# A change to a kernel

A Trainium2 kernel in raw Bass. Each change is traced through the code before it is run; then its result is given, and at the end why.

## The inputs

From the reference program:

~~~python
kernel_name = 'mk_seq_preln_d2_jaxref_r8_26b24a'
~~~

The reference program's inputs, by name, type and shape:

~~~text
L0_attn_x: float32 [2, 1024, 128]
L0_attn_ln_scale: float32 [128]
L0_attn_ln_bias: float32 [128]
L0_attn_Wq: float32 [128, 1024]
L0_attn_Wkv: float32 [128, 512]
L0_attn_qn_scale: float32 [64]
L0_attn_qn_bias: float32 [64]
L0_attn_kn_scale: float32 [64]
L0_attn_kn_bias: float32 [64]
L0_attn_Wout: float32 [1024, 128]
L0_ffn_W1: float32 [8, 128, 512]
L0_ffn_b1: float32 [8, 512]
L0_ffn_W2: float32 [8, 512, 128]
L0_ffn_b2: float32 [8, 128]
L0_ffn_Wr: float32 [128, 8]
L0_ffn_br: float32 [8]
L0_ffn_gamma: float32 [128]
L0_ffn_beta: float32 [128]
L1_attn_key_in: float32 [256, 4, 128]
L1_attn_value_in: float32 [256, 4, 128]
L1_attn_ln_g: float32 [128]
L1_attn_ln_b: float32 [128]
L1_attn_Wu: float32 [256, 128]
L1_attn_bu: float32 [256]
L1_attn_Wv: float32 [256, 128]
L1_attn_bv: float32 [256]
L1_attn_Wb: float32 [128, 128]
L1_attn_bb: float32 [128]
L1_attn_qqw: float32 [128]
L1_attn_qqb: float32 [128]
L1_attn_qkw: float32 [128]
L1_attn_qkb: float32 [128]
L1_attn_lqw: float32 [128]
L1_attn_lqb: float32 [128]
L1_attn_lkw: float32 [128]
L1_attn_lkb: float32 [128]
L1_attn_Wo: float32 [128, 256]
L1_attn_bo: float32 [128]
L1_attn_w_rel: float32 [127]
L1_ffn_w_gate: int32 [384, 128]
L1_ffn_w_up: int32 [384, 128]
L1_ffn_w_down: int32 [128, 384]
~~~

## The kernel

This version passes the check below. Parts that the changes do not touch are left out, as marked.

~~~python
from contextlib import ExitStack
import numpy as np
import concourse.bass as bass
from concourse import mybir
F32 = mybir.dt.float32
F32R = mybir.dt.float32r
I32 = mybir.dt.int32
U32 = mybir.dt.uint32
ALU = mybir.AluOpType
ACT = mybir.ActivationFunctionType
AX_X = mybir.AxisListType.X
P = 128
BATCH, SEQ, DIM = 2, 1024, 128
TILES = SEQ // P
HEADS, GROUPS, DH = 16, 4, 64
INNER, KV = HEADS * DH, GROUPS * DH
NORMED = HEADS + GROUPS
# ... lines 18 to 20 left out
EH, S = 256, 128
# ... lines 22 to 28 left out
PAIRS = HEADS // 2 // GROUPS
QB = 2 * P
WIDE = PAIRS * QB
# ... lines 32 to 35 left out
V_AT, U_AT, K_AT, Q_AT = 0, KV, KV + INNER, 2 * KV + INNER
PROJ = Q_AT + INNER
LOG_EXP = 6
T = 4
CW = T * P
# ... lines 41 to 43 left out
W_UVB, W_O, W_GATE, W_UP, W_DOWN, W_TILES = 0, 5, 7, 10, 13, 16
def column(v):
    return v.rearrange("(p a) -> p a", a=1)
def row(v):
    return v.rearrange("(a n) -> a n", a=1)
def everywhere(v, parts=P):
    return v.partition_broadcast(parts)
def over_last(t, n):
    return t.unsqueeze(2).broadcast_to([t.shape[0], t.shape[1], n])
def over_mid(t, m):
    return t.unsqueeze(1).broadcast_to([t.shape[0], m, t.shape[1]])
def build(nc, a, turn, out):
    with ExitStack() as ctx:
        def sb(name, shape, dt=F32, where=ctx):
            return where.enter_context(nc.sbuf_tensor(name, shape, dt))
        def sem(name):
            return ctx.enter_context(nc.semaphore(name))
        psum = ctx.enter_context(nc.psum_tensor("psum", [P, 4096], F32))
# ... lines 62 to 64 left out
        wt = sb("wt", [P, W_TILES * P])
# ... lines 66 to 78 left out
        first_layer(nc, a, xv, x, ident, wt, psum, sb, sem, shared)
        rest(nc, a, x, ident, wt, psum, sb, sem, out, shared, turn)
def first_layer(nc, a, xv, x, ident, wt, psum, sb, sem, c):
    with ExitStack() as own:
        def mine(name, shape, dt=F32):
            return sb(name, shape, dt, own)
        wproj = mine("wproj", [P, PROJ])
        wmean = mine("wmean", [P, NORMED])
        wout = mine("wout", [P, HEADS // 2, DIM])
        vecs = mine("vecs", [P, 4, DH])
        cross = mine("cross", [P, 4, DH])
        shift = mine("shift", [P, 2, DH])
        firsts = mine("firsts", [P, 2, HEADS])
        aln_s = mine("aln_s", [P, 1])
        aln_b = mine("aln_b", [P, 1])
        qk_s = mine("qk_s", [P, 2])
        qk_o = mine("qk_o", [P, 2])
        stats = mine("stats1", [P, TILES, 6])
        mv = mine("mv1", [P, TILES, 2])
        st = mine("st", [P, BATCH, 3, TILES])
        hst = mine("hst", [P, 3, NORMED])
        eps = mine("eps", [P, 1])
        xnt = mine("xnt", [P, BATCH, SEQ])
        qh = mine("qh", [P, HEADS // 2, SEQ], F32R)
        ql = mine("ql", [P, HEADS // 2, SEQ], F32R)
        kh = mine("kh", [P, GROUPS, SEQ], F32R)
        kl = mine("kl", [P, GROUPS, SEQ], F32R)
# ... lines 106 to 112 stand in the diff
        work = space[:, TILES * UW:]
        acc = [work[:, i * UW:(i + 1) * UW].rearrange("p (h q) -> p h q", h=2) for i in range(2)]
        tail = work[:, 2 * UW:3 * UW].rearrange("p (h q) -> p h q", h=2)
        ot = work[:, 3 * UW:3 * UW + WIDE]
        rinv = work[:, 3 * UW + WIDE:4 * UW]
        at = 0
        spaces = []
        for size in (NORMED * DH, TURNED * P, TURNED * P, TURNED * P, NORMED * DH, NORMED * DH, W_TILES * P, (W_TILES - W_GATE) * P):
            spaces.append(space[:, at:at + size])
            at += size
        hsq, turns = spaces[0:2]
        qn = turns[:, 0:INNER].rearrange("p (h d) -> p h d", d=DH)
        kn = turns[:, INNER:].rearrange("p (g t d) -> p g t d", t=2, d=DH)
        t1 = [t.rearrange("p (h q) -> p h q", q=P) for t in spaces[2:4]]
        qk_raw = spaces[4:6]
        raw = spaces[6]
        rawi = spaces[7].bitcast(I32)
        folding = spaces[2][:, 0:INNER].rearrange("p (h d) -> p h d", d=DH)
# ... lines 131 to 134 left out
        vec_in = sem("vec_in")
        aln_in = sem("aln_in")
# ... lines 137 to 141 left out
        w_float = sem("w_float")
        w_turned = sem("w_turned")
        w_kept = sem("w_kept")
        dve_step = sem("dve_step")
# ... lines 146 to 148 left out
        root_made = sem("root_made")
        xn_made = sem("xn_made")
        xn_turned = sem("xn_turned")
        xnt_made = sem("xnt_made")
        w_centred = sem("w_centred")
        w_folded = sem("w_folded")
        shift_made = sem("shift_made")
        norm_projected = sem("norm_projected")
# ... lines 157 to 174 left out
        part_made = sem("part_made")
        max_made = sem("max_made")
# ... lines 177 to 182 left out
        out_kept = sem("out_kept")
        sums_made = sem("sums_made")
        log_made = sem("log_made")
        rinv_made = sem("rinv_made")
        fix_made = sem("fix_made")
        ot_made = sem("ot_made")
        y_made = sem("y_made")
        x_added = sem("x_added")
        small = [(c["gamma"][:, :], everywhere(a["L0_ffn_gamma"])), (c["beta"][:, :], everywhere(a["L0_ffn_beta"])),
                 (c["wr"][:, :], a["L0_ffn_Wr"]), (c["br"][:, :], row(a["L0_ffn_br"])),
                 (c["lng"][:, :], column(a["L1_attn_ln_g"])), (c["lnb"][:, :], column(a["L1_attn_ln_b"])),
                 (c["bo"][:, :], everywhere(a["L1_attn_bo"])),
                 (c["rel"][:, 0:1], everywhere(a["L1_attn_w_rel"][CHUNK - 1:CHUNK])),
                 (c["rel"][:, 1:2], everywhere(a["L1_attn_w_rel"][CHUNK - 2:CHUNK - 1])),
                 (c["rel"][:, 2:3], everywhere(a["L1_attn_w_rel"][CHUNK - 1:CHUNK]))]
        biases = [a["L1_attn_bu"][0:P], a["L1_attn_bu"][P:EH], a["L1_attn_bv"][0:P], a["L1_attn_bv"][P:EH], a["L1_attn_bb"]]
        small += [(c["uvb_bias"][:, e:e + 1], column(v)) for e, v in enumerate(biases)]
        small += [(c["qk_cols"][:, n:n + 1], column(a[f"L1_attn_{v}"])) for n, v in enumerate(("qqw", "qkw", "qqb", "qkb"))]
# ... lines 201 to 207 stand in the diff
        def rows(h):
            return slice(h * DH, (h + 1) * DH)
        def place(m):
            return divmod(m, GROUPS)
        def queries(t, m):
            at, g = place(m)
            return t[:, PAIRS * g:PAIRS * (g + 1), at * QB:(at + 1) * QB]
        block = own.enter_context(nc.Block())
        @block.sync
        def _(sp):
            sp.dma_start(x[:, 0], xv[0]).then_inc(x_in[0], 16)
# ... lines 219 to 228 stand in the diff
                sp.dma_start(dst, src).then_inc(shared_in, 16)
            for b in range(BATCH):
                for m in range(SLOTS):
                    n = SLOTS * b + m
                    at, g = place(m)
                    sp.wait_ge(low_made, TILES * b + 2 * at + 2)
                    for pair in range(4):
                        t, hp = divmod(pair, PAIRS)
                        sp.wait_ge(max_made, 4 * n + pair + 1)
                        for h in range(2):
                            sp.dma_start(ql[h * DH:h * DH + 1, PAIRS * g + hp, at * QB + t * P:at * QB + (t + 1) * P].bitcast(F32),
                                         nmx[n % 2][:, pair, h:h + 1], allow_slow_non_contiguous=True).then_inc(max_placed[n % 2], 16)
        @block.gpsimd
        def _(pool):
            pool.memset(ident[:, :], 0.0).then_inc(pool_step, 1)
            pool.memset(c["ones_square"][:, :], 1.0).then_inc(pool_step, 1)
            pool.wait_ge(pool_step, 1)
            pool.affine_select(out=ident[:, :], in_=ident[:, :], compare_op=ALU.not_equal, fill=1.0, base=0,
                               pattern=[[-1, P]], channel_multiplier=1).then_inc(ident_made, 1)
            pool.wait_ge(ident_made, 1)
            pool.memset(qk_s[:, 0:1], DH ** -0.5).then_inc(marks_made, 1)
# ... lines 250 to 252 left out
            for h in range(2):
                pool.memset(qk_s[h * DH:h * DH + 1, 1:2], 0.0).then_inc(marks_made, 1)
                pool.wait_ge(marks_made, 2 + 2 * h)
                pool.memset(qk_o[h * DH:h * DH + 1, 1:2], 1.0).then_inc(marks_made, 1)
                pool.wait_ge(marks_made, 3 + 2 * h)
            for b in range(BATCH):
                def high(j):
# ... lines 260 to 264 left out
                    pool.tensor_tensor(kl[:, :, at], t1[j % 2][:, HEADS // 2:, :], kh[:, :, at].bitcast(F32),
                                       ALU.subtract).then_inc(keys_low_made, 1)
# ... lines 267 to 275 left out
                for m in range(SLOTS):
                    n = SLOTS * b + m
                    to = acc[n % 2]
                    for u in range(1, ADDED + 1):
# ... lines 280 to 285 left out
                        pool.tensor_tensor(to, pt[0] if u == 1 else to, pt[u], ALU.add)\
                            .then_inc(pool_added, 1 if m < SLOTS - 1 or u < ADDED else 2)
                    if m < SLOTS - 1:
                        pool.wait_ge(pool_added, ADDS * n + ADDED)
                        pool.wait_ge(tail_made, 2 * (n + 1))
                        pool.tensor_tensor(to, to, tail, ALU.add).then_inc(pool_added, 1)
        @block.tensor
        def _(pe):
            def turn_x(b, to):
                pe.wait_ge(xn_made, b + 1)
                for j in range(TILES):
                    last = pe.transpose(to[:, j * P:(j + 1) * P], xn[b][:, j, :], ident[:, :])
                last.then_inc(xn_turned, 1)
            def turn_w(first, end, to):
                for t in range(first, end):
                    last = pe.transpose(to[:, (t - first) * P:(t - first + 1) * P], raw[:, t * P:(t + 1) * P], ident[:, :])
                last.then_inc(w_turned, 1)
            pe.wait_ge(ident_made, 1)
            turn_x(0, psum[:, 0:SEQ])
            for b in range(BATCH):
                def project(j, bank):
                    cols = slice(bank * 512, (bank + 1) * 512)
                    return pe.matmul(proj[:, cols], xnt[:, b, j * P:(j + 1) * P], wproj[:, cols], start=True, stop=True)
                def project_norms(j):
                    if b or j:
                        pe.wait_ge(hsq_made, TILES * b + j)
                    for bank in (3, 4):
# ... lines 313 to 318 stand in the diff
                        pe.wait_ge(v_made, TILES * b + j)
# ... lines 320 to 326 stand in the diff
                project_values(0)
                for j in range(TILES):
                    if j + 1 < TILES:
                        project_norms(j + 1)
                        project_values(j + 1)
                    pe.wait_ge(qn_made, TILES * b + j + 1)
                    if b or j:
                        pe.wait_ge(t1_made, TILES * b + j)
                    pe.wait_ge(twin_made, TILES * b + j + 1)
                    for h in range(TURNED):
                        last = pe.transpose(qnt[:, h * P:(h + 1) * P], turns[:, h * P:(h + 1) * P], ident[:, :])
# ... lines 338 to 350 stand in the diff
                    pair, half = divmod(k, 2)
                    t, hp = divmod(pair, PAIRS)
                    if k == 0 and m == 0:
# ... lines 354 to 363 stand in the diff
                def tile_scores(m, kt):
                    n = SLOTS * b + m
                    g = place(m)[1]
# ... lines 367 to 373 stand in the diff
                        pe.wait_ge(exp_made, 2 * (TILES * n + kt - 1))
                    keys = slice(kt * P, (kt + 1) * P)
                    for k, (key, query) in enumerate(((kh, qh), (kh, ql), (kl, qh))):
                        for h in range(2):
                            last = pe.matmul(key_scores[kt % 2][h].rearrange("p (a q) -> p a q", a=PAIRS), key[rows(h), g, keys],
                                             queries(query[rows(h)], m), start=(k == 0), stop=(k == 2))
                            if k == 2:
                                last.then_inc(key_scored, 1)
                def tile_values(m, kt):
                    n = SLOTS * b + m
                    pe.wait_ge(exp_made, 2 * (TILES * n + kt + 1))
                    if kt == 0 and n:
                        pe.wait_ge(out_kept, n)
                    for h in range(2):
                        last = pe.matmul(outp[rows(h), :], vb[:, place(m)[1], kt, :], pt[kt][:, h, :],
                                         start=(kt == 0), stop=(kt == TILES - 1))
                    last.then_inc(pv_made, 1)
                def add_up(m):
# ... lines 392 to 399 left out
                    for k, term in enumerate(terms):
                        for h in range(2):
                            last = pe.matmul(sums[rows(h), :], c["ones_square"][:, 0:DH], term[:, h, :],
                                             start=(k == 0), stop=(k == len(terms) - 1))
                    last.then_inc(sums_made, 1)
                def project_out(m):
                    n = SLOTS * b + m
                    g = place(m)[1]
                    pe.wait_ge(ot_made, n + 1)
                    pe.wait_ge(wout_in, 16)
                    for t in range(2):
                        for hp in range(PAIRS):
                            for s in range(2):
                                at = hp * QB + t * P + s * DH
                                last = pe.matmul(sums[rows(s), t * P:(t + 1) * P], ot[:, at:at + DH], wout[:, PAIRS * g + hp, :],
                                                 start=(hp == 0), stop=(hp == PAIRS - 1))
                    last.then_inc(y_made, 1)
                for ph in range(4 * SLOTS + LAG + 8):
                    m, k = divmod(ph, 4)
                    if m < SLOTS:
                        unit_scores(m, 2 * k)
                    m, k = divmod(ph - LAG, 4)
                    if 0 <= m < SLOTS:
                        tile_scores(m, 2 * k)
                        tile_scores(m, 2 * k + 1)
# ... lines 425 to 430 stand in the diff
                        tile_values(m, 2 * k + 1)
                    m, k = divmod(ph - LAG - 5, 4)
                    if 0 <= m < SLOTS and k == 0:
                        add_up(m)
                    if 0 <= m < SLOTS and k == 3:
# ... lines 436 to 441 stand in the diff
            act.dma_start(raw[:, W_O * P:W_GATE * P], a["L1_attn_Wo"]).then_inc(r_in, 16)
            act.dma_start(rawi[:, 0:HID1].rearrange("p (t d) -> p t d", t=HT), a["L1_ffn_w_gate"].rearrange("(t p) d -> p t d", p=P)).then_inc(r_in, 16)
            act.dma_start(rawi[:, HID1:2 * HID1].rearrange("p (t d) -> p t d", t=HT), a["L1_ffn_w_up"].rearrange("(t p) d -> p t d", p=P)).then_inc(r_in, 16)
            act.dma_start(rawi[:, 2 * HID1:3 * HID1], a["L1_ffn_w_down"]).then_inc(r_in, 16)
            def root(b):
                act.wait_ge(var_made, b + 1)
                act.activation(st[:, b, 1, :], st[:, b, 0, :], ACT.Sqrt).then_inc(root_made, 1)
            act.wait_ge(eps_made, 1)
            act.activation(hst[:, 1, 0:1], eps[:, :], ACT.Sqrt)
            root(0)
            act.wait_ge(aln_in, 32)
            act.wait_ge(xn_turned, 1)
            act.activation(xnt[:, 0, :], psum[:, 0:SEQ], ACT.Identity, bias=aln_b[:, 0:1], scale=aln_s[:, 0:1]).then_inc(xnt_made, 1)
            for b in range(BATCH):
                def scale(j):
                    act.wait_ge(qn_turned, TILES * b + j + 1)
                    if b == 0 and j == 0:
                        act.wait_ge(marks_made, 5)
                        act.wait_ge(shift_made, 1)
                    if j >= 2:
                        act.wait_ge(high_made, TILES * b + j - 1)
                        act.wait_ge(low_made, TILES * b + j - 1)
                        act.wait_ge(keys_low_made, TILES * b + j - 1)
                    act.activation(t1[j % 2][:, HEADS // 2:, :].rearrange("p h q -> p (h q)"), qnt[:, HEADS // 2 * P:], ACT.Identity,
                                   bias=qk_o[:, 1:2], scale=qk_s[:, 1:2]).then_inc(t1_keys_made, 1)
                    act.activation(t1[j % 2][:, 0:HEADS // 2, :].rearrange("p h q -> p (h q)"), qnt[:, 0:HEADS // 2 * P], ACT.Identity,
                                   bias=qk_o[:, 0:1], scale=qk_s[:, 0:1]).then_inc(t1_made, 1)
                for j in range(TILES):
                    act.wait_ge(norm_projected, TILES * b + j + 1)
                    act.activation(hsq, proj[:, K_AT:PROJ], ACT.Square).then_inc(hsq_made, 1)
                    act.wait_ge(projected, TILES * b + j + 1)
                    if j >= 2:
                        act.wait_ge(qn_made, TILES * b + j - 1)
                    act.activation(qk_raw[j % 2], proj[:, U_AT:K_AT + KV], ACT.Copy).then_inc(raw_made, 1)
                    act.activation(vb[:, :, j, :], proj[:, V_AT:V_AT + KV].rearrange("p (g d) -> p g d", d=DH), ACT.Copy).then_inc(v_made, 1)
                    act.wait_ge(hsum, TILES * b + j + 1)
# ... lines 478 to 491 stand in the diff
                def exps(m, kt):
                    n = SLOTS * b + m
                    if m:
                        act.wait_ge(pv_made, TILES * (n - 1) + kt + 1)
                        if kt <= ADDED:
                            act.wait_ge(pool_added, ADDS * (n - 1) + max(kt, 1))
                        else:
                            act.wait_ge(tail_made, 2 * n)
                    for h in range(2):
                        act.wait_ge(key_scored, 2 * (TILES * n + kt) + h + 1)
                        act.activation(pt[kt][:, h, :], key_scores[kt % 2][h], ACT.Exp).then_inc(exp_made, 1)
                for ph in range(LAG, 4 * SLOTS + LAG + 8):
                    m, k = divmod(ph - LAG - 5, 4)
                    n = SLOTS * b + m
                    if 0 <= m < SLOTS and k == 0:
                        act.wait_ge(pv_made, TILES * (n + 1))
                        if n:
                            act.wait_ge(y_made, n)
                        act.activation(ot, outp, ACT.Copy).then_inc(out_kept, 1)
                    if 0 <= m < SLOTS and k == 1:
                        act.wait_ge(sums_made, n + 1)
                        if n:
                            act.wait_ge(ot_made, n)
                        act.activation(rinv, sums, ACT.Ln).then_inc(log_made, 1)
                        act.wait_ge(log_made, n + 1)
                        act.activation(rinv, rinv, ACT.Exp, scale=-1.0).then_inc(rinv_made, 1)
                    m, k = divmod(ph - LAG, 4)
                    if m < SLOTS:
                        exps(m, 2 * k)
                        exps(m, 2 * k + 1)
        @block.vector
        def _(dve):
            steps = [0]
            def link(ins):
                steps[0] += 1
                ins.then_inc(dve_step, 1)
                dve.wait_ge(dve_step, steps[0])
            def variances(b):
                for j in range(TILES):
                    last = dve.bn_aggr(mv[:, j, :], stats[:, j, :])
                link(last)
                dve.tensor_scalar(st[:, b, 0, :], mv[:, :, 1], 1.0 + ATT_EPS, ATT_EPS * LN_EPS, ALU.mult, ALU.add).then_inc(var_made, 1)
            def moments(b):
                dve.wait_ge(x_in[b], 16)
# ... lines 536 to 547 stand in the diff
                dve.tensor_tensor(cross[:, 0:2, :], vecs[:, 0:2, :], over_mid(s_k, 2), ALU.mult)
                link(dve.tensor_tensor(cross[:, 2:4, :], vecs[:, 0:2, :], over_mid(b_k, 2), ALU.mult))
                centred = wproj[:, Q_AT:PROJ].rearrange("p (h d) -> p h d", d=DH)
                folded = wproj[:, U_AT:U_AT + INNER].rearrange("p (h d) -> p h d", d=DH)
                dve.tensor_tensor(folded, centred, over_mid(cross[:, 0, :], HEADS), ALU.mult)
                link(dve.tensor_tensor(folding, centred, over_mid(cross[:, 2, :], HEADS), ALU.mult))
                dve.tensor_reduce(firsts[:, 0, :], folding, AX_X, ALU.add)
                link(dve.tensor_copy(firsts[:, 1, :], folded[:, :, 0]))
                link(dve.tensor_tensor(folded, folded, over_last(firsts[:, 1, :], DH), ALU.subtract))
                dve.tensor_copy(folded[:, :, 0], firsts[:, 0, :]).then_inc(w_folded, 1)
            def shifts():
                for h in range(2):
                    dve.tensor_scalar(shift[:, h, 1:], cross[:, 1, 1:], cross[:, 1, 0:1], None, ALU.subtract)
                    last = dve.tensor_reduce(shift[:, h, 0:1], cross[:, 3, :], AX_X, ALU.add)
                link(last)
                dve.wait_ge(ident_made, 1)
                link(dve.tensor_tensor(diagonal, shift[:, :, :].rearrange("p h d -> p (h d)"), ident[:, :], ALU.mult))
                link(dve.tensor_reduce(qk_o[:, 0:1], diagonal, AX_X, ALU.add))
                dve.tensor_scalar(qk_o[:, 0:1], qk_o[:, 0:1], DH ** -0.5, None, ALU.mult).then_inc(shift_made, 1)
# ... lines 567 to 578 stand in the diff
                def low(j):
                    dve.wait_ge(high_made, TILES * b + j + 1)
                    dve.tensor_tensor(ql[:, :, j * P:(j + 1) * P], t1[j % 2][:, 0:HEADS // 2, :],
                                      qh[:, :, j * P:(j + 1) * P].bitcast(F32), ALU.subtract).then_inc(low_made, 1)
                for j in range(TILES):
                    n = TILES * b + j
                    dve.wait_ge(hsq_made, n + 1)
                    dve.tensor_reduce(hst[:, 0, :], hsq.rearrange("p (h d) -> p h d", d=DH), AX_X, ALU.add)\
                       .then_inc(hsum, 1)
                    dve.wait_ge(hroot_made, n + 1)
                    dve.reciprocal(hst[:, 2, :], hst[:, 1, :]).then_inc(hinv_made, 1)
                    dve.wait_ge(hinv_made, n + 1)
                    if j:
                        dve.wait_ge(qn_turned, n)
                    dve.wait_ge(raw_made, n + 1)
                    heads_raw = qk_raw[j % 2].rearrange("p (h d) -> p h d", d=DH)
                    dve.tensor_tensor(kn[:, :, 0, :], heads_raw[:, HEADS:, :], over_last(hst[:, 2, 0:GROUPS], DH), ALU.mult).then_inc(kn_made, 1)
                    dve.tensor_tensor(qn, heads_raw[:, 0:HEADS, :], over_last(hst[:, 2, GROUPS:], DH), ALU.mult).then_inc(qn_made, 1)
                    if j >= 2:
                        low(j - 2)
                    if b == 0 and j == 1:
                        dve.wait_ge(r_in, 16 * N_RAW)
# ... lines 601 to 610 stand in the diff
                    pair, half = divmod(k, 2)
                    to = part[:, pair % 2, :, :]
# ... lines 613 to 625 stand in the diff
                    if m:
                        dve.wait_ge(pool_added, ADDS * n)
                    dve.tensor_tensor(tail[:, h, :], pt[TILES - 2][:, h, :], pt[TILES - 1][:, h, :], ALU.add).then_inc(tail_made, 1)
                def correct(m, step):
# ... lines 630 to 644 stand in the diff
                    dve.wait_ge(y_made, n + 1)
                    if n:
                        dve.wait_ge(x_added, n)
                    dve.tensor_tensor(at, at, sums[:, 0:QB].rearrange("p (t d) -> p t d", d=DIM), ALU.subtract).then_inc(x_added, 1)
                for ph in range(4 * SLOTS + LAG + 10):
                    mine_at, mine_k = divmod(ph, 4)
                    m, k = divmod(ph - LAG - 5, 4)
                    if mine_at < SLOTS:
                        largest(mine_at, 2 * mine_k)
                    if k == 0 and 0 < m <= SLOTS:
                        add(m - 1)
                    if k == 2 and 0 <= m < SLOTS:
                        correct(m, 1)
                    if k == 3 and -1 <= m < SLOTS - 1:
                        add_tail(m + 1, 0)
                    if mine_at < SLOTS:
                        largest(mine_at, 2 * mine_k + 1)
                    if ph == 1:
# ... lines 663 to 670 left out
def rest(nc, a, x, ident, wt, psum, sb, sem, out, c, turn):
    gamma, beta, bo, ones, br, wr = c["gamma"], c["beta"], c["bo"], c["ones_square"], c["br"], c["wr"]
    with ExitStack() as own:
        def mine(name, shape, dt=F32):
            return sb(name, shape, dt, own)
# ... lines 676 to 697 left out
        heads = mine("heads", [P, BATCH, 2, CW])
# ... lines 699 to 756 left out
        def wide(m):
            return psum[:, (m % 4) * CW:(m % 4 + 1) * CW]
        def by_token(m):
            return psum[:, (4 + m % 2) * CW:(5 + m % 2) * CW]
        def other(m):
            return psum[:, (6 + m % 2) * CW:(7 + m % 2) * CW]
# ... lines 763 to 793 left out
        def _(sp):
            sp.dma_start(turn_q[:, :], turn).then_inc(turn_in, 16)
            for b in range(BATCH):
                sp.wait_ge(chosen_made, b + 1)
                es = [sp.value_load(chosen[0:1, b, k:k + 1], min_val=0, max_val=EXPERTS - 1) for k in range(TOP)]
                for k, e in enumerate(es):
                    sp.dma_start(w1s[:, b, k, :], a["L0_ffn_W1"][bass.ds(e, 1), :, :].rearrange("e d f -> d (e f)")).then_inc(up_in[b], 16)
                for k, e in enumerate(es):
                    sp.dma_start(b1s[:, b, k, :], a["L0_ffn_b1"][bass.ds(e, 1), :].rearrange("e (t f) -> f (e t)", f=P), allow_slow_non_contiguous=True).then_inc(b1_in[b], 16)
                for k, e in enumerate(es):
                    sp.dma_start(w2s[:, b, k, :, :], a["L0_ffn_W2"][bass.ds(e, 1), :, :].rearrange("e (t f) d -> f (e t) d", f=P)).then_inc(down_in[b], 16)
                    sp.dma_start(b2s[:, b, k, :], a["L0_ffn_b2"][bass.ds(e, 1), :]).then_inc(down_in[b], 16)
            for n, ch in enumerate(PAIRED):
                b, h = batch_half(ch)
                sp.wait_ge(x_final, n + 1)
                sp.dma_start(out[b].rearrange("(p j) d -> p j d", j=TILES)[:, T * h:T * (h + 1), :], xc(ch)).then_inc(stored, 16)
            sp.wait_ge(stored, 16 * CHUNKS)
# ... lines 811 to 856 left out
        def _(pe):
# ... lines 858 to 888 left out
            def gau_in(n, ch):
                pe.wait_ge(rows_kept, CHUNKS + n + 1)
                for e in range(IN):
                    m = FIRST_IN + n * IN + e
                    wait_wide(pe, m)
                    pe.matmul(wide(m), wt[:, e * P:(e + 1) * P], turned[:, ch, :], start=True, stop=True).then_inc(uvb_made, 1)
            def turn_position(h):
                pe.wait_ge(heads_made, h + 1)
                pe.wait_ge(turn_in, 16)
                pe.matmul(next_other(), turn_q[:, :], heads[:, 1, 0, :], start=True, stop=True).then_inc(turned_q, 1)
# ... lines 899 to 902 left out
            def gau_out(h):
                for l in range(BATCH):
                    wait_by_token(pe, CHUNKS + 2 * h + l)
                    pe.wait_ge(mix_made, h + 1)
                    for t in range(T):
                        for e in range(2):
                            last = pe.matmul(by_token(CHUNKS + 2 * h + l)[:, t * P:(t + 1) * P], mix[:, l, e, t * P:(t + 1) * P],
                                             wt[:, (W_O + e) * P:(W_O + e + 1) * P], start=(e == 0), stop=(e == 1))
                    last.then_inc(gau_made, 1)
            def gate_up(n):
                pe.wait_ge(rows_kept, 2 * CHUNKS + n + 1)
                for k in range(HT):
                    for s, w in enumerate((W_GATE, W_UP)):
                        m = FIRST_PAIR + 2 * (n * HT + k) + s
                        wait_wide(pe, m)
                        last = pe.matmul(wide(m), wt[:, (w + k) * P:(w + k + 1) * P], turned[:, PAIRED[n], :], start=True, stop=True)
                    last.then_inc(pair_made, 1)
            def down(n):
# ... lines 921 to 925 left out
                for t in range(T):
                    for k in range(HT):
                        last = pe.matmul(by_token(n)[:, t * P:(t + 1) * P], hid1[n % 2][:, k, t * P:(t + 1) * P],
                                         wt[:, (W_DOWN + k) * P:(W_DOWN + k + 1) * P], start=(k == 0), stop=(k == HT - 1))
# ... lines 930 to 985 left out
        def _(act):
            def keep(n, ch, scale=None, bias=None, total=None):
                act.wait_ge(rows_turned, n + 1)
                at = other(OTHER.index(("rows", n)))
                if scale is None:
                    act.activation(turned[:, ch, :], at, ACT.Copy, **({} if total is None else dict(accum_out=total))).then_inc(rows_kept, 1)
# ... lines 992 to 1008 left out
            def relus(h):
                for i, n in enumerate((0, 2, 1)):
# ... lines 1011 to 1051 left out
        def _(dve):
            steps = [0]
            def link(ins):
                steps[0] += 1
                ins.then_inc(step, 1)
                dve.wait_ge(step, steps[0])
            def moments(k, rows, eps, outer=0.0):
                for t in range(T):
                    last = dve.bn_stats(stats[:, k, t, :], rows[:, t, :])
                link(last)
                for t in range(T):
                    last = dve.bn_aggr(mv[:, k, t, :], stats[:, k, t, :])
                link(last)
# ... lines 1065 to 1068 left out
            def normalise(k, rows, ch, which=0):
                dve.wait_ge(inv_made, k + 1)
                for t in range(T):
                    last = dve.tensor_scalar(y0[:, ch, t, :], rows[:, t, :], mv[:, k, t, 0:1], inv[:, k, which, t:t + 1], ALU.subtract, ALU.mult)
                last.then_inc(rows_made, 1)
            def route(b):
                r = router[:, b, :, :]
                dve.wait_ge(logits_made, b + 1)
                link(dve.scalar_tensor_tensor(out=r[:, 0, :], in0=by_token(b)[0:1, 0:EXPERTS], scalar=1.0 / SEQ, in1=br[:, :],
                                              op0=ALU.mult, op1=ALU.add))
                link(dve.tensor_reduce(wv[:, b, 3:4], r[:, 0, :], AX_X, ALU.max))
                dve.tensor_scalar(r[:, 1, :], r[:, 0, :], wv[:, b, 3:4], None, ALU.subtract).then_inc(shifted, 1)
                dve.wait_ge(exp_made, b + 1)
                link(dve.reciprocal(wv[:, b, 2:3], wv[:, b, 2:3]))
                link(dve.tensor_scalar(r[:, 3, :], r[:, 2, :], wv[:, b, 2:3], None, ALU.mult))
                link(dve.max(r[:, 4, :], r[:, 3, :]))
                dve.max_index(chosen[:, b, :], r[:, 4, :], r[:, 3, :]).then_inc(chosen_made, 1)
                dve.tensor_tensor(r[:, 5, 0:1], r[:, 4, 1:2], r[:, 4, 0:1], ALU.subtract).then_inc(shifted, 1)
                dve.wait_ge(exp_w, b + 1)
                link(dve.tensor_scalar(r[:, 6, 1:2], r[:, 6, 0:1], 1.0, None, ALU.add))
                link(dve.reciprocal(wv[:, b, 0:1], r[:, 6, 1:2]))
                dve.tensor_tensor(wv[:, b, 1:2], wv[:, b, 0:1], r[:, 6, 0:1], ALU.mult).then_inc(wv_made, 1)
            def weigh(b):
                dve.wait_ge(wb_spread, b + 1)
                link(dve.tensor_copy(wb[:, b, :], by_token(b)[:, P:P + TOP]))
# ... lines 1094 to 1097 left out
                link(dve.tensor_scalar(b2w[:, b, 0, :], b2s[:, b, 0, :], wv[:, b, 0:1], None, ALU.mult))
                dve.scalar_tensor_tensor(out=b2w[:, b, 1, :], in0=b2s[:, b, 1, :], scalar=wv[:, b, 1:2], in1=b2w[:, b, 0, :],
                                         op0=ALU.mult, op1=ALU.add).then_inc(w2_scaled, 1)
            def after_ffn(ch):
# ... lines 1102 to 1107 left out
                for t in range(T):
                    last = dve.scalar_tensor_tensor(out=y[:, t, :], in0=y[:, t, :], scalar=mv[:, k, t, 0:1], in1=gamma[:, :],
                                                    op0=ALU.subtract, op1=ALU.mult)
                link(last)
# ... lines 1112 to 1121 left out
                for t in range(T):
                    last = dve.tensor_scalar(y[:, t, :], xc(ch)[:, t, :], mv[:, k, t, 0:1], inv[:, k, 1, t:t + 1], ALU.subtract, ALU.mult)
                last.then_inc(rows_made, 1)
            def gau_heads(h):
# ... lines 1126 to 1128 left out
                for l, n in ((1, 0), (0, 1), (0, 0), (1, 1)):
                    last = dve.tensor_scalar(heads[:, l, n, :], uvb[:, 2 * l + h, IN - 1, :], c["qk_cols"][:, n:n + 1],
                                             c["qk_cols"][:, 2 + n:3 + n], ALU.mult, ALU.add)
                last.then_inc(heads_made, 1)
            def gau_same(h):
                dve.wait_ge(heads_made, h + 1)
                dve.tensor_tensor(prod[:, 0, :], heads[:, 0, 0, :], heads[:, 0, 1, :], ALU.mult).then_inc(prod_made, 1)
                dve.tensor_tensor(prod[:, 2, :], heads[:, 1, 0, :], heads[:, 1, 1, :], ALU.mult).then_inc(prod_made, 1)
            def gau_cross(h):
                dve.wait_ge(turned_q, h + 1)
                dve.tensor_tensor(prod[:, 1, :], other(OTHER.index(("turned_q", 4 * h))), heads[:, 0, 1, :], ALU.mult).then_inc(prod_made, 1)
                link(dve.tensor_tensor(vu[:, 0, :, :], uvb[:, h, 2:4, :], uvb[:, h, 0:2, :], ALU.mult))
            def gau_mix(h, between=lambda k: None):
# ... lines 1142 to 1149 left out
                link(dve.tensor_tensor(vu[:, 2, :, :], vu[:, 2, :, :], over_mid(kern[:, 2, :], 2), ALU.mult))
# ... lines 1151 to 1159 left out
            def last_rows(n):
                normalise(3 * CHUNKS + n, xc(PAIRED[n]), PAIRED[n])
# ... lines 1162 to 1176 left out
            for ch in (0, 1):
                normalise(ch, xc(ch), ch)
# ... lines 1179 to 1181 left out
            for ch in (2, 3):
                normalise(ch, xc(ch), ch)
# ... lines 1184 to 1220 left out
def turn_of_position_1():
    half = S // 2
    angle = np.float32(10000.0) ** (-np.arange(half, dtype=np.float32) / np.float32(half))
    cos, sin = np.cos(angle), np.sin(angle)
    turn = np.zeros((S, S), np.float32)
    at = np.arange(half)
    turn[at, at] = turn[at + half, at + half] = cos
    turn[at, at + half] = -sin
    turn[at + half, at] = sin
# ... lines 1230 to 1246 left out
~~~

## The check

Each version is built for the chip and then run in the instruction-level simulator with its race detector on. The run must end, and the outputs must be finite and agree with the reference within bounds. A version can fail by a data race, a semaphore race, a deadlock, NaN or inf, wrong values, a read of memory that it has not written, or a refusal by the build. The simulator fills memory that was never written with NaN and refuses most reads of bytes that still belong to an earlier tile.

## Change 1, to the kernel above

~~~diff
--- before.py
+++ after.py
@@ -106,7 +106,6 @@
         vb = mine("vb", [P, GROUPS, TILES, DH])
         part = mine("part", [P, 2, 2, 2])
         nmx = [mine(f"nmx{i}", [P, 4, 2]) for i in range(2)]
-        fix = mine("fix", [P, WIDE])
         space = mine("space", [P, 12 * SEQ])
         UW = 2 * WIDE
         pt = [space[:, k * UW:(k + 1) * UW].rearrange("p (h q) -> p h q", h=2) for k in range(TILES)]
@@ -201,7 +200,9 @@
         N_RAW = 7
         proj = psum[:, 0:PROJ]
         qnt = psum[:, PROJ:PROJ + TURNED * P]
-        scores = psum[:, 0:2 * 512]
+        def scores(m, k):
+            pair = k % 3 if m == 0 else 0
+            return psum[:, 2 * pair * 512:2 * (pair + 1) * 512]
         key_scores = [[psum[:, (2 + 2 * u + h) * 512:(3 + 2 * u + h) * 512] for h in range(2)] for u in range(2)]
         outp = psum[:, 6 * 512:7 * 512]
         sums = psum[:, 7 * 512:8 * 512]
@@ -219,10 +220,6 @@
             sp.dma_start(wproj[:, Q_AT:PROJ], a["L0_attn_Wq"]).then_inc(w_in, 16)
             sp.dma_start(wproj[:, K_AT:K_AT + KV], a["L0_attn_Wkv"][:, 0:KV]).then_inc(w_in, 16)
             sp.dma_start(wproj[:, V_AT:V_AT + KV], a["L0_attn_Wkv"][:, KV:2 * KV]).then_inc(w_in, 16)
-            for k, name in enumerate(("qn_scale", "qn_bias", "kn_scale", "kn_bias")):
-                sp.dma_start(vecs[:, k, :], everywhere(a[f"L0_attn_{name}"])).then_inc(vec_in, 16)
-            sp.dma_start(aln_s[:, :], column(a["L0_attn_ln_scale"])).then_inc(aln_in, 16)
-            sp.dma_start(aln_b[:, :], column(a["L0_attn_ln_bias"])).then_inc(aln_in, 16)
             sp.dma_start(x[:, 1], xv[1]).then_inc(x_in[1], 16)
             sp.dma_start(wout[:, :, :], a["L0_attn_Wout"].rearrange("(h p) d -> p h d", p=P)).then_inc(wout_in, 16)
             for dst, src in small:
@@ -313,6 +310,8 @@
                         project(j, bank)
                     if b or j:
                         pe.wait_ge(raw_made, TILES * b + j)
+                    else:
+                        pe.wait_ge(w_folded, 1)
                     project(j, 2).then_inc(norm_projected, 1)
                 def project_values(j):
                     if b or j:
@@ -320,7 +319,7 @@
                     project(j, 0)
                     project(j, 1).then_inc(projected, 1)
                 pe.wait_ge(xnt_made, b + 1)
-                pe.wait_ge(w_folded, 1)
+                pe.wait_ge(w_centred, 1)
                 if b:
                     pe.wait_ge(x_added, SLOTS * b)
                 project_norms(0)
@@ -338,13 +337,7 @@
                     last.then_inc(qn_turned, 1)
                 pe.wait_ge(hsq_made, TILES * (b + 1))
                 pe.wait_ge(v_made, TILES * (b + 1))
-                if b == 0:
-                    pe.wait_ge(w_float, 1)
-                    turn_w(0, 12, psum[:, 1024:2560])
                 pe.wait_ge(t1_made, TILES * (b + 1))
-                if b == 0:
-                    turn_w(12, W_TILES, psum[:, 2560:3072])
-                    turn_x(1, psum[:, 3072:4096])
                 def unit_scores(m, k):
                     n = SLOTS * b + m
                     at, g = place(m)
@@ -354,10 +347,12 @@
                         pe.wait_ge(keys_high_made, TILES * (b + 1))
                     if k == 0 and g == 0:
                         pe.wait_ge(high_made, TILES * b + 2 * at + 2)
-                    if n or k:
-                        pe.wait_ge(part_made, 2 * 4 * n + k)
+                    if m == 0 and k >= 3:
+                        pe.wait_ge(part_made, 8 * n + k - 2)
+                    if m:
+                        pe.wait_ge(part_made, 8 * n + k)
                     for h in range(2):
-                        last = pe.matmul(scores[:, h * 512:(h + 1) * 512],
+                        last = pe.matmul(scores(m, k)[:, h * 512:(h + 1) * 512],
                                          qh[rows(h), PAIRS * g + hp, at * QB + t * P:at * QB + (t + 1) * P],
                                          kh[rows(h), g, half * 512:(half + 1) * 512], start=True, stop=True)
                     last.then_inc(scored, 1)
@@ -367,7 +362,6 @@
                     if kt == 0:
                         if m == 0:
                             pe.wait_ge(keys_low_made, TILES * (b + 1))
-                            pe.wait_ge(w_kept, 2)
                             pe.wait_ge(xnt_made, BATCH)
                         pe.wait_ge(max_placed[n % 2], 16 * 8 * (n // 2 + 1))
                     if TILES * n + kt >= 2:
@@ -425,6 +419,15 @@
                     m, k = divmod(ph, 4)
                     if m < SLOTS:
                         unit_scores(m, 2 * k + 1)
+                    if b == 0 and ph == 0:
+                        pe.wait_ge(w_float, 1)
+                        turn_w(0, 8, psum[:, 3072:4096])
+                    if b == 0 and ph == 1:
+                        pe.wait_ge(w_kept, 1)
+                        turn_w(8, W_TILES, psum[:, 3072:4096])
+                    if b == 0 and ph == 2:
+                        pe.wait_ge(w_kept, 2)
+                        turn_x(1, psum[:, 3072:4096])
                     m, k = divmod(ph - LAG - 1, 4)
                     if 0 <= m < SLOTS:
                         tile_values(m, 2 * k)
@@ -436,6 +439,10 @@
                         project_out(m)
         @block.scalar
         def _(act):
+            for k, name in enumerate(("qn_scale", "qn_bias", "kn_scale", "kn_bias")):
+                act.dma_start(vecs[:, k, :], everywhere(a[f"L0_attn_{name}"])).then_inc(vec_in, 16)
+            act.dma_start(aln_s[:, :], column(a["L0_attn_ln_scale"])).then_inc(aln_in, 16)
+            act.dma_start(aln_b[:, :], column(a["L0_attn_ln_bias"])).then_inc(aln_in, 16)
             act.dma_start(raw[:, 0:2 * P].rearrange("p (t d) -> p t d", t=2), a["L1_attn_Wu"].rearrange("(t p) d -> p t d", p=P)).then_inc(r_in, 16)
             act.dma_start(raw[:, 2 * P:4 * P].rearrange("p (t d) -> p t d", t=2), a["L1_attn_Wv"].rearrange("(t p) d -> p t d", p=P)).then_inc(r_in, 16)
             act.dma_start(raw[:, 4 * P:5 * P], a["L1_attn_Wb"]).then_inc(r_in, 16)
@@ -478,14 +485,14 @@
                     act.activation(hst[:, 1, :], hst[:, 0, :], ACT.Sqrt, bias=eps[:, 0:1], scale=1.0 / DH).then_inc(hroot_made, 1)
                     if j:
                         scale(j - 1)
-                    if b == 0 and j == 4:
+                    if b == 0 and j == 3:
                         root(1)
                 scale(TILES - 1)
                 if b == 0:
                     act.wait_ge(w_turned, 1)
-                    act.activation(wt[:, 0:12 * P], psum[:, 1024:2560], ACT.Copy).then_inc(w_kept, 1)
+                    act.activation(wt[:, 0:8 * P], psum[:, 3072:4096], ACT.Copy).then_inc(w_kept, 1)
                     act.wait_ge(w_turned, 2)
-                    act.activation(wt[:, 12 * P:], psum[:, 2560:3072], ACT.Copy).then_inc(w_kept, 1)
+                    act.activation(wt[:, 8 * P:], psum[:, 3072:4096], ACT.Copy).then_inc(w_kept, 1)
                     act.wait_ge(xn_turned, 2)
                     act.activation(xnt[:, 1, :], psum[:, 3072:4096], ACT.Identity, bias=aln_b[:, 0:1], scale=aln_s[:, 0:1]).then_inc(xnt_made, 1)
                 act.add_instruction(mybir.InstLoadActFuncSet(name=nc.get_next_instruction_name(), act_func_set_id=LOG_EXP, ins=[], outs=[]))
@@ -536,12 +543,14 @@
                 for j in range(TILES):
                     last = dve.bn_stats(stats[:, j, :], x[:, b, j, :])
                 link(last)
-            def normalise(b):
-                dve.wait_ge(root_made, b + 1)
-                link(dve.reciprocal(st[:, b, 2, :], st[:, b, 1, :]))
-                for j in range(TILES):
+            def normalise(b, first, end):
+                if first == 0:
+                    dve.wait_ge(root_made, b + 1)
+                    link(dve.reciprocal(st[:, b, 2, :], st[:, b, 1, :]))
+                for j in range(first, end):
                     last = dve.tensor_scalar(xn[b][:, j, :], x[:, b, j, :], mv[:, j, 0:1], st[:, b, 2, j:j + 1], ALU.subtract, ALU.mult)
-                last.then_inc(xn_made, 1)
+                if end == TILES:
+                    last.then_inc(xn_made, 1)
             def fold():
                 s_q, s_k, b_k = vecs[:, 0:1, :], vecs[:, 2, :], vecs[:, 3, :]
                 dve.wait_ge(vec_in, 64)
@@ -567,12 +576,13 @@
             dve.memset(eps[:, :], ATT_EPS).then_inc(eps_made, 1)
             moments(0)
             variances(0)
+            heads = wproj[:, K_AT:PROJ].rearrange("p (h d) -> p h d", d=DH)
+            normalise(0, 0, TILES)
             dve.wait_ge(w_in, 48)
-            heads = wproj[:, K_AT:PROJ].rearrange("p (h d) -> p h d", d=DH)
             link(dve.tensor_reduce(wmean[:, :], heads, AX_X, ALU.add))
             link(dve.tensor_scalar(wmean[:, :], wmean[:, :], 1.0 / DH, None, ALU.mult))
-            normalise(0)
-            link(dve.tensor_tensor(heads, heads, over_last(wmean[:, :], DH), ALU.subtract))
+            dve.tensor_tensor(heads, heads, over_last(wmean[:, :], DH), ALU.subtract).then_inc(w_centred, 1)
+            dve.wait_ge(w_centred, 1)
             fold()
             shifts()
             for b in range(BATCH):
@@ -601,10 +611,9 @@
                         dve.tensor_scalar(raw[:, W_GATE * P:], rawi[:, :], SCALE1, None, ALU.mult).then_inc(w_float, 1)
                     if b == 0 and j == 2:
                         moments(1)
-                    if b == 0 and j == 3:
                         variances(1)
-                    if b == 0 and j == 5:
-                        normalise(1)
+                    if b == 0 and j >= 4:
+                        normalise(1, 2 * j - 8, 2 * j - 6)
                 low(TILES - 2)
                 def largest(m, k):
                     n = SLOTS * b + m
@@ -613,13 +622,13 @@
                     if half == 0 and 4 * n + pair >= 2:
                         dve.wait_ge(max_made, 4 * n + pair - 1)
                     dve.wait_ge(scored, 8 * n + k + 1)
-                    dve.tensor_reduce(to[:, half, :], scores.rearrange("p (h k) -> p h k", h=2), AX_X, ALU.max, negate=True)\
+                    dve.tensor_reduce(to[:, half, :], scores(m, k).rearrange("p (h k) -> p h k", h=2), AX_X, ALU.max, negate=True)\
                        .then_inc(part_made, 1)
                     if half:
                         if k == 1 and n >= 2:
                             dve.wait_ge(max_placed[n % 2], 16 * 8 * (n // 2))
                         dve.wait_ge(part_made, 8 * n + k + 1)
-                        dve.tensor_tensor(nmx[n % 2][:, pair, :], to[:, 0, :], to[:, 1, :], ALU.min).then_inc(max_made, 1)
+                        dve.tensor_reduce(nmx[n % 2][:, pair, :], to.rearrange("p f h -> p h f"), AX_X, ALU.min).then_inc(max_made, 1)
                 def add_tail(m, h):
                     n = SLOTS * b + m
                     dve.wait_ge(exp_made, 2 * TILES * (n + 1))
@@ -630,15 +639,15 @@
                     n = SLOTS * b + m
                     if step == 0:
                         dve.wait_ge(rinv_made, n + 1)
-                        dve.tensor_tensor(fix[:, :], sums, rinv, ALU.mult).then_inc(fix_made, 1)
+                        dve.tensor_tensor(sums, sums, rinv, ALU.mult).then_inc(fix_made, 1)
                     else:
                         dve.wait_ge(fix_made, 2 * n + 1)
-                        dve.scalar_tensor_tensor(out=fix[:, :], in0=fix[:, :], scalar=2.0, in1=rinv, op0=ALU.subtract, op1=ALU.mult).then_inc(fix_made, 1)
+                        dve.scalar_tensor_tensor(out=sums, in0=sums, scalar=2.0, in1=rinv, op0=ALU.subtract, op1=ALU.mult).then_inc(fix_made, 1)
                 def scale(m):
                     n = SLOTS * b + m
                     dve.wait_ge(fix_made, 2 * n + 2)
                     dve.wait_ge(out_kept, n + 1)
-                    dve.tensor_tensor(ot, ot, fix[:, :], ALU.mult).then_inc(ot_made, 1)
+                    dve.tensor_tensor(ot, ot, sums, ALU.mult).then_inc(ot_made, 1)
                 def add(m):
                     n = SLOTS * b + m
                     at = x[:, b, 2 * place(m)[0]:2 * place(m)[0] + 2, :]
~~~

### Trace

1. The hunks in order.
 - `fix` (512 floats per partition) is dropped.
 - `scores` becomes a function: bank pairs 0-1, 2-3 and 4-5 for m == 0, else banks 0-1.
 - Six loads (`vec_in`, `aln_in`) move from the SP queue to the ACT queue.
 - The PE's start needs `w_centred`; only the first `project(0, 2)` needs `w_folded`.
 - `turn_w` and `turn_x(1)` move from before the scores into phases 0, 1 and 2, all in banks 6-7, split 8 + 8 tiles.
 - The `part_made` waits change; the `w_kept` wait leaves `tile_scores`.
 - On ACT, `root(1)` moves to j == 3 and the `wt` copies change shape.
 - On DVE, `normalise` is chunked and `normalise(0)` precedes the `w_in` wait; `variances(1)` moves to j == 2.
 - `largest` reduces with `ALU.min` instead of a two-input min.
 - `correct` and `scale` use `sums` (bank 7) in place of `fix`.

2. Sizes. INNER is 1024 and KV 256, so V_AT is 0, U_AT 256, K_AT 1280, Q_AT 1536 and PROJ 2560. `proj` is banks 0-4. HEADS // 2 + GROUPS is 12, so `qnt` is banks 5-7. PAIRS is 2, QB 256, WIDE 512 and UW 1024. SBUF use only shrinks.

3. Moved loads. DVE waits `vec_in` 64 for four loads and ACT waits `aln_in` 32 for two. Each semaphore waits for its full total, so the queue does not matter. ACT issues them before any of its waits, so no cycle arises.

4. Early projection: can the PE read `wproj` while `fold` writes it? Banks 3 and 4 read columns 1536:2560, the centred query weights, which `fold` only reads. `fold` writes `wproj[:, U_AT:U_AT + INNER]`, columns 256:1280. Bank 2 reads 1024:1536 and overlaps, but `pe.wait_ge(w_folded, 1)` stands in the else branch before `project(j, 2)`. Banks 0 and 1 follow on the same queue. `w_centred` comes after `dve.wait_ge(w_in, 48)`, so the V columns have landed too. `w_centred` was already declared; the printed code shows one increment, and DVE itself waits for it before `fold()`.

5. `normalise(0, 0, TILES)` before `w_in` needs `root_made` 1. ACT gives that after `eps_made` and `var_made` 1, both issued earlier by DVE. No cycle.

6. Batch 1 statistics. At j = 2 DVE runs `moments(1)`, which ends in `link`, then `variances(1)`, which raises `var_made` to 2. It overwrites `mv`, whose batch 0 reader is an earlier DVE instruction with many waits between. ACT's `root(1)` at j = 3 comes after its `hroot_made` 4, so DVE j = 3 is not held by it. DVE j = 4 calls `normalise(1, 0, 2)` and waits `root_made` 2. The last call is j = 7 with (6, 8); end equals TILES, so `xn_made` reaches 2. The chunks 0-2, 2-4, 4-6 and 6-8 cover all eight tiles.

7. Where is `xn[1]`? Its definition is left out. The listed spaces add up to 1280 + 3·1536 + 2·1280 + 2048 + 768 = 11264, leaving 1024 floats, exactly one `xn`. Writing starts one trip earlier than before, at j = 4. If it shares bytes with `xn[0]`, `turn_x(0)` was read out long before: `xnt_made` 1 precedes every projection, and DVE has waited `hsq_made` 5.

8. Score banks for m = 0. Units k = 0, 1 and 2 write pairs 0, 1 and 2 with no `part_made` wait. The earlier users are `proj` and `qnt`: the PE has waited `hsq_made`, `v_made` (issued after `raw_made` on ACT) and `t1_made` for all tiles. k = 3 reuses pair 0 and waits `8n + 1`, the completion of unit 0. k = 7 reuses pair 1 (7 % 3 = 1) and waits `8n + 5`, the completion of unit 4, also pair 1. For m = 1, k = 0 the wait is 8n with n one higher, so all eight units are reduced. In batch 1 the pairs were written by projections that waited for `x_added` 4 per batch, and the same three waits follow.

9. Do pairs 1 and 2 meet `key_scores` (banks 2-5)? `tile_scores(0, 0)` waits `max_placed[n % 2]` at 128·(n // 2 + 1). That takes all eight DMAs of unit group n, each behind `max_made`, and the fourth `max_made` follows reduction 7. So banks 2-5 are free. Groups m ≥ 1 stay in banks 0-1.

10. Turns in banks 6-7. At phase 0 the PE waits `w_float`, set by DVE at j = 1, and writes 8 tiles into 3072:4096; the ACT readers of `qnt` are past by `t1_made`. ACT copies 1024 columns to `wt[:, 0:8 * P]`, giving `w_kept` 1. Phase 1 waits for that and turns tiles 8 to 15; phase 2 waits `w_kept` 2 and turns `xn[1]`. Each rewrite follows its reader. `outp` and `sums` are first written after `tile_scores`, which waits `xnt_made` 2, the last of these reads. That wait covers the dropped `w_kept` one.

11. Deadlock: could `tile_scores(0, 0)` wait for `xnt_made` 2 before phase 2 has issued `turn_x`? LAG is left out. `tile_scores(0, 0)` also waits for unit 7, which is issued late in phase 3, so the passing code needs LAG of at least 4. Phase 2 therefore comes first. The PE at phase 1 needs `part_made` 1 through unit 3. DVE reaches `largest(0, 0)` without needing ACT's weight copies, and ACT reaches its `w_turned` wait after `scale(TILES - 1)`. No ring closes.

12. Does anything overwrite `raw` (8448:10496) or the last 1024 floats while the later turns still read? `pt`, `acc`, `tail`, `ot` and `rinv` overlay them. ACT's exponentials need `key_scored`, which follows the turns on the PE and ACT's own `xnt` copy. The users of the work buffers come after exponentials. Closed by the order around `xnt_made`.

13. Reduction by min. `to` is [P, 2 halves, 2 heads]; "p f h -> p h f" puts the halves innermost and X reduces them to [P, 2], the shape of `nmx[n % 2][:, pair, :]`. `dve.wait_ge(part_made, 8 * n + k + 1)` precedes it, and the `max_made` wait still protects reuse of `part`. The values are negated maxima, so min is right.

14. `sums` as scratch. Each instruction has one PSUM tensor input, `sums`, with `rinv` or `ot` in SBUF, so the Trainium skill's limit of one PSUM input on VectorE holds, and fp32 is a legal write. ACT's Ln read precedes `rinv_made`, for which step 0 waits. Step 1 waits `fix_made` 2n + 1 and `scale` waits 2n + 2. The PE writes bank 7 next in `project_out`, behind `ot_made` n + 1, with `start=True` on hp = 0, so DVE's data is not accumulated onto. `outp` is a different bank.

15. `add_up(m + 1)` also writes bank 7 and its waits are left out. The passing code already had DVE's `add` read `sums[:, 0:QB]` after `project_out(m)`. That read comes after the new accesses in DVE order, so a guard behind `x_added` covers them. The sign is kept: (s·r − 2)·r is −1/s, and `add` subtracts.

16. Weighing. No fault was found. The riskiest access is the use of banks 2-5 for first-unit scores against `key_scores`, closed by the `max_placed` wait; next is DVE writing bank 7, closed by `ot_made`. What remains is the unseen `xn` placement and `add_up` waits. A pass is forecast.

Verdict before the run: it passes the check (chance of passing: 85 in 100).

### Result

The version passed the check. It also gave the right result on a Trainium2 chip.

## Why change 1 passed

A near version failed with a data race:

~~~text
RaceCondition: Single-core race (core 0)
WRITE(wproj) without proper synchronization with prior op READ(wproj) which is PE instruction #11, but this WRITE is only synchronized with PE instructions through #0.
Prior Instruction I-1224 :  PE Matmult out=[dt.float32@psum_set+1024:[[4096, 128], [1, 512]]] in=[dt.float32@wproj_set+1024:[[2560, 128], [1, 512]], dt.float32@xnt_set:[[2048, 128], [1, 128]]] start_tensor_calc=True stop_tensor_calc=True tile_size=(128, 128) tile_position=(0, 0)  update:S[norm_projected]++1
[cut]
~~~

From that version to this one (the hunks that bear on the fault; 4 others are left out):

~~~diff
--- before.py
+++ after.py
@@ -311,4 +311,6 @@
                     if b or j:
                         pe.wait_ge(raw_made, TILES * b + j)
+                    else:
+                        pe.wait_ge(w_folded, 1)
                     project(j, 2).then_inc(norm_projected, 1)
                 def project_values(j):
@@ -322,5 +324,4 @@
                     pe.wait_ge(x_added, SLOTS * b)
                 project_norms(0)
-                pe.wait_ge(w_folded, 1)
                 project_values(0)
                 for j in range(TILES):
~~~

The easiest place to break was the early start of the projections. The PE now begins batch 0 on `pe.wait_ge(w_centred, 1)`, while DVE goes straight on to `fold()`, which writes `wproj[:, U_AT:U_AT + INNER]`, columns 256:1280. `project_norms(0)` first runs banks 3 and 4, columns 1536:2560, which `fold` only reads. Its last matmul, `project(j, 2)`, reads columns 1024:1536, so columns 1024:1280 are shared. The new `else` branch, `pe.wait_ge(w_folded, 1)`, stands directly before it. Banks 0 and 1 come later in the PE's program, behind that same wait.

The near version placed this wait after `project_norms(0)`. Its message names a PE matmul reading `wproj_set+1024` with 512 columns, writing `psum_set+1024` and updating `norm_projected`: exactly `project(j, 2)`. The writer's instruction is cut off; it is likely one of `fold`'s writes to `folded`. The rule, from the message, is that a write needs synchronization with an earlier read of the same bytes; the write was ordered only after PE instructions through #0. Moving the wait one matmul earlier makes the read follow the increment at the end of `fold`. The relocated turns in banks 6-7 are a separate change, held by `w_kept` and `xnt_made`. This version passed both the check and the chip run; the near version on a chip: not run.

The trace in hindsight. Step 4 decided it and found the guarded overlap.

Step 7 is false: "768" should be 9·128 = 1152, since W_TILES − W_GATE is 9. The spaces sum to 11648, not "11264", leaving 640 of 12288 floats, not "1024 floats, exactly one `xn`". Step 12's "last 1024 floats" repeats the error. Step 12 is also wrong that `pt` overlays `raw`: its eight slots of 1024 floats end at 8192, below 8448.

Step 8's "`x_added` 4 per batch" is false: the wait is `SLOTS * b`, and four values of `at` times four groups make 16.

Steps 7, 11 and 15 rested on left-out lines (the place of `xn`, LAG, the waits of `add_up`). The pass settles that no race, deadlock or wrong value arose there in the simulator; the chip run adds only that its result was right.

To carry over. When a consumer's wait is relaxed to an earlier stage of a buffer that is still being rewritten, list the column range of each matmul and put the later wait before the first one that overlaps the rewritten columns.
